# A change to a kernel

A Trainium2 kernel in raw Bass. Each change is traced through the code before it is run; then its result is given, and at the end why.

## The inputs

The reference program's inputs, by name, type and shape:

~~~text
x: float32 [2, 2048, 512]
itok_B_0_15: int32 [2]
itok_B_0_7: int32 [2]
L0_cond_down_W: float32 [128, 512]
L0_cond_down_b: float32 [128]
L0_cond_up_W: float32 [512, 128]
L0_cond_up_b: float32 [512]
L0_cond_expert_W: float32 [16, 128, 128]
L0_cond_expert_b: float32 [16, 128]
L0_cond_domain_emb: float32 [16, 128]
L0_cond_ln_gamma: float32 [512]
L0_cond_ln_beta: float32 [512]
L1_cond_Wi: float32 [8, 512, 2048]
L1_cond_bi: float32 [8, 2048]
L1_cond_Wo: float32 [8, 2048, 512]
L1_cond_bo: float32 [8, 512]
L1_cond_gamma: float32 [8, 512]
L1_cond_beta: float32 [8, 512]
~~~

## The kernel

This version passes the check below. Parts that the changes do not touch are left out, as marked.

~~~python
from contextlib import ExitStack
import concourse.bass as bass
from concourse import mybir
ALU = mybir.AluOpType
ACT = mybir.ActivationFunctionType
F32 = mybir.dt.float32
F32R = mybir.dt.float32r
I32 = mybir.dt.int32
P = 128
BATCH, SEQ, D = 2, 2048, 512
A = 128
FF = 2048
E0, E1 = 16, 8
EPS0, EPS1 = 1e-5, 1e-12
TOK = 512
SUB = TOK // P
HALF = TOK // 2
KD = D // P
CH = FF // P
BLK = 32
TILES = BATCH * SEQ // TOK
PER_BATCH = SEQ // TOK
# ... lines 23 to 29 stand in the diff
    with ExitStack() as ctx:
        def sb(name, shape, dt=F32):
            return ctx.enter_context(nc.sbuf_tensor(name, shape, dt))
        def sem(name):
            return ctx.enter_context(nc.semaphore(name))
        w_raw = sb("w_raw", [P, CH, 2, D])
        wi = sb("wi", [P, WI_RING, 2, KD, P], F32R)
        wo = sb("wo", [P, WO_RING, 2, D], F32R)
        x1t = [sb(f"x1t{i}", [P, 2, KD, TOK], F32R) for i in range(2)]
        rows = sb("rows", [P, 2, SUB, D])
        h = sb("h", [P, H_RING, 2, TOK], F32R)
        xt_raw = sb("xt_raw", [P, KD, TOK])
        xt = sb("xt", [P, 2, 2, TOK], F32R)
# ... lines 43 to 56 stand in the diff
        vec0 = sb("vec0", [P, 2, D])
# ... lines 58 to 69 stand in the diff
        warm = sb("warm", [P, 1])
        neghalf = sb("neghalf", [P, 1])
        stats = [sb(f"stats{i}", [P, SUB, 6]) for i in range(2)]
        mv = [sb(f"mv{i}", [P, SUB, 2]) for i in range(2)]
        var = [sb(f"var{i}", [P, SUB]) for i in range(2)]
        rstd = [sb(f"rstd{i}", [P, SUB]) for i in range(2)]
        ps_h = ctx.enter_context(nc.psum_tensor("ps_h", [P, 2, TOK], F32))
        acc = ctx.enter_context(nc.psum_tensor("acc", [P, SUB, D], F32))
        ps0 = ctx.enter_context(nc.psum_tensor("ps0", [P, 2, TOK], F32))
# ... lines 79 to 85 stand in the diff
            return slice(j % 2 * 2, j % 2 * 2 + 2)
        def h_slot(t, c):
            return x1t[0][:, :, c - CH + 2, :] if t == TILES - 1 and c >= CH - 2 else h[:, c % H_RING, :, :]
        def wo_slot(t, c):
            return x1t[0][:, :, c - CH + KD, :] if t == TILES - 1 and c >= CH - 2 else wo[:, c % WO_RING, :, :]
        def hidden_bank(t, c):
# ... lines 92 to 105 stand in the diff
        xt_landed = sem("xt_landed")
        rows_landed = [sem(f"rows_landed{s}") for s in range(SUB)]
        w_landed = [sem(f"w_landed{c}") for c in range(CH)]
        y_stored = [sem(f"y_stored{s}") for s in range(SUB)]
        idx_ready = sem("idx_ready")
# ... lines 111 to 117 stand in the diff
        wi_hi, wi_lo = sem("wi_hi"), sem("wi_lo")
        wo_hi, wo_lo = sem("wo_hi"), sem("wo_lo")
        mm1_done, mm2_done = sem("mm1_done"), sem("mm2_done")
        gelu_done, h_split = sem("gelu_done"), sem("h_split")
        sum_ready = [sem("sum0_ready"), sem("sum1_ready")]
# ... lines 123 to 129 stand in the diff
        xb_ready = sem("xb_ready")
        stats_ready = [sem("stats0_ready"), sem("stats1_ready")]
        stats_seen = [sem("stats0_seen"), sem("stats1_seen")]
# ... lines 133 to 139 left out
        def wait(eng, s, value):
            if not isinstance(value, int) or value > 0:
                eng.wait_ge(s, value)
        def ahead(t, bt, bu, c):
            return (t, bt, c) if c < CH else (t + 1, bu, c - CH)
        def for_tiles(tile):
            for t in range(TILES):
                tile(t, t % 2, t // PER_BATCH, (t + 1) // PER_BATCH if t + 1 < TILES else None)
        block = ctx.enter_context(nc.Block())
# ... lines 149 to 172 stand in the diff
            e1 = [sp.value_load(idx[0:1, 1, b:b + 1], min_val=0, max_val=E1 - 1) for b in range(BATCH)]
# ... lines 174 to 193 stand in the diff
                sp.wait_ge(xb_ready, s + 1)
# ... lines 195 to 201 stand in the diff
                sp.dma_start(out_d[t, s, :, :], rows[:, parity, s, :]).then_inc(y_stored[s], 16)
            def load_rows(u, s, parity):
                sp.wait_ge(y_stored[s], 16 * (u - 1))
                sp.dma_start(rows[:, parity, s, :], x_d[u, s, :, :]).then_inc(rows_landed[s], 16)
# ... lines 206 to 214 left out
            for t in range(1, TILES - 1):
                turn(t, t % 2, t + 2 < TILES)
                if t % PER_BATCH == PER_BATCH - 1:
                    for c in range(CH):
                        sp.wait_ge(wi_lo, CH * t + c + 1)
                        sp.wait_ge(wo_lo, CH * t + c + 1)
# ... lines 221 to 225 left out
            for s in range(SUB):
                sp.wait_ge(y_stored[s], 16 * TILES)
        @block.gpsimd
# ... lines 229 to 237 stand in the diff
                pool.wait_ge(wi_hi, CH * t + c + 1)
                slot = wi[:, c % WI_RING, :, :, :]
                pool.tensor_tensor(slot[:, 1], w_raw[:, c, 0, :].rearrange("p (k i) -> p k i", k=KD),
                                   slot[:, 0].bitcast(F32), ALU.subtract).then_inc(wi_lo, 1)
            def wo_rest(t, c):
                pool.wait_ge(wo_hi, CH * t + c + 1)
                slot = wo_slot(t, c)
                pool.tensor_tensor(slot[:, 1], w_raw[:, c, 1, :], slot[:, 0].bitcast(F32),
                                   ALU.subtract).then_inc(wo_lo, 1)
# ... lines 247 to 250 left out
            def add_up_bias(u, bu, s, parity):
                pool.wait_ge(rows_landed[s], 16 * (u + 1))
                pool.sem_inc(rows_seen, 1)
                r = rows[:, parity, s, :]
                pool.tensor_tensor(r, r, up_b[:, bu, :], ALU.add).then_inc(xb_ready, 1)
            def add_out_bias(u, bu, s, parity):
                pool.wait_ge(turned, SUB * u + s + 1)
                pool.sem_inc(turned_seen, 1)
# ... lines 259 to 298 stand in the diff
                for c in range(CH):
                    if more or c + WI_AHEAD < CH:
# ... lines 301 to 309 stand in the diff
                        else:
                            inverse_root(1, t - 1, c - 1)
                    if more and c in NORM_AT:
                        inverse_root(0, t + 1, NORM_AT.index(c))
                    if more or c + WO_AHEAD < CH:
                        wo_rest(*ahead(t, bt, bu, c + WO_AHEAD)[::2])
# ... lines 316 to 319 left out
                    if isinstance(t, int) and t == 0 and c == CH - 1:
                        pool.wait_ge(up_b_ready, 2)
                        pool.wait_ge(ffn_landed[1], 16)
# ... lines 323 to 327 left out
        def _(act):
            act.dma_start(down_raw[:, :], down_d).then_inc(down_landed, 16)
            for j in (0, 1):
# ... lines 331 to 348 stand in the diff
                act.activation(ps0[:, 0, :], ps0[:, 0, :], ACT.Gelu, bias=down_b).then_inc(hid_hi, 1)
# ... lines 350 to 361 stand in the diff
            def wo_round(t, bt, c):
                act.wait_ge(w_landed[c], 16 * (bt + 1))
                if t == TILES - 1 and c >= CH - 2:
                    act.wait_ge(mm1_done, CH * t)
                else:
                    wait(act, mm2_done, SUB * (CH * t + c - WO_RING + 1))
                act.activation(wo_slot(t, c)[:, 0, :], w_raw[:, c, 1, :], ACT.Copy).then_inc(wo_hi, 1)
            def gelu(t, c, parity):
# ... lines 370 to 374 left out
                act.wait_ge(mm1_done, CH * t + c + 1)
                bias = bi[:, 0, c:c + 1] if first else bi_now[:, parity, c:c + 1]
# ... lines 377 to 425 stand in the diff
            xt_round(1, 1)
            for c in range(EARLY):
                gelu(0, c, 0)
            copy_bias(1, ps0[:, 1, :])
            def tile(t, parity, bt, bu):
# ... lines 431 to 451 left out
        def _(dve):
            steps = [0]
            def step(ins):
# ... lines 455 to 460 stand in the diff
            step(dve.tensor_tensor(ids[:, 3, :], ids[:, 1, :], ids[:, 2, :], ALU.add))
            dve.tensor_scalar(idx[:, 1, :], ids[:, 3, :], 0.0, float(E1 - 1), ALU.max, ALU.min).then_inc(idx_ready, 1)
            is_valid, is_not = flags[:, 0:BATCH], flags[:, BATCH:2 * BATCH]
            step(dve.tensor_scalar(is_valid, ids[:, 0, :], 0.0, None, ALU.is_ge))
            step(dve.tensor_scalar(is_not, ids[:, 0, :], float(E0), None, ALU.is_lt))
            step(dve.tensor_tensor(is_valid, is_valid, is_not, ALU.mult))
            dve.tensor_scalar(is_not, is_valid, -1.0, 1.0, ALU.mult, ALU.add).then_inc(flags_ready, 1)
            def split(dst_hi, dst_lo, src):
                step(dve.tensor_copy(dst_hi, src))
                step(dve.tensor_tensor(dst_lo, src, dst_hi.bitcast(F32), ALU.subtract))
# ... lines 471 to 497 stand in the diff
                    dve.bn_stats(stats[blk][:, s, :], part(s)).then_inc(stats_ready[blk], 1)
                for s in subs:
                    dve.wait_ge(stats_ready[blk], SUB * t + s + 1)
                    dve.sem_inc(stats_seen[blk], 1)
                    dve.bn_aggr(mv[blk][:, s, :], stats[blk][:, s, :]).then_inc(mv_ready[blk], 1)
                for s in subs:
                    dve.wait_ge(mv_ready[blk], SUB * t + s + 1)
                    dve.tensor_scalar(var[blk][:, s:s + 1], mv[blk][:, s, 1:2], eps, None,
                                      ALU.add).then_inc(var_ready[blk], 1)
                for s in subs:
                    dve.scalar_tensor_tensor(out=part(s), in0=part(s), scalar=mv[blk][:, s, 0:1], in1=gamma,
                                             op0=ALU.subtract, op1=ALU.mult).then_inc(centered[blk], 1)
                for s in subs:
                    dve.wait_ge(centered[blk], SUB * t + s + 1)
                    dve.wait_ge(rstd_ready[blk], SUB * t + s + 1)
                    dve.scalar_tensor_tensor(out=row(s), in0=part(s), scalar=rstd[blk][:, s:s + 1], in1=beta,
                                             op0=ALU.mult, op1=ALU.add).then_inc(done, 1)
            def adapter_sum(u, s, parity, bank):
                r = rows[:, parity, s, :]
                dve.wait_ge(up_done, SUB * u + s + 1)
                dve.wait_ge(xb_ready, SUB * u + s + 1)
                dve.tensor_tensor(bank, bank, r, ALU.add).then_inc(sum_ready[0], 1)
            def adapter_rows(u, subs, parity, bank):
                normalize(0, u, subs, bank, lambda s: rows[:, parity, s, :], g0, be0, EPS0, x1_ready)
            def turn_blocks(u, s, parity):
                dve.wait_ge(x1_ready, SUB * u + s + 1)
                for q in range(P // BLK):
                    for g in range(P // BLK):
                        src = chunks(rows[q * BLK:(q + 1) * BLK, parity, s, :])[:, :, g * BLK:(g + 1) * BLK]
                        dst = chunks(ps0[g * BLK:(g + 1) * BLK, s % 2, :])[:, :, q * BLK:(q + 1) * BLK]
                        last = dve.transpose(dst, src)
                last.then_inc(turned, 1)
            def x1t_rest(u, s, parity):
                dve.wait_ge(x1t_hi, SUB * u + s + 1)
                part = x1t[parity][:, :, :, s * P:(s + 1) * P]
                dve.tensor_tensor(part[:, 1], chunks(ps0[:, s % 2, :]), part[:, 0].bitcast(F32),
                                  ALU.subtract).then_inc(x1t_split, 1)
            def h_rest(t, c):
                dve.wait_ge(gelu_done, CH * t + c + 1)
                dve.tensor_tensor(h_slot(t, c)[:, 1, :], hidden_bank(t, c), h_slot(t, c)[:, 0, :].bitcast(F32),
                                  ALU.subtract).then_inc(h_split, 1)
            def take_acc(t, s, parity):
# ... lines 540 to 546 left out
                dve.tensor_tensor(to, acc[:, s, :], r, ALU.add).then_inc(sum_ready[1], 1)
# ... lines 548 to 551 left out
            def last_stats(s):
                t = TILES - 1
                dve.wait_ge(sum_ready[1], SUB * t + s + 1)
                dve.bn_stats(stats[1][:, s, :], acc[:, s, :]).then_inc(stats_ready[1], 1)
# ... lines 556 to 558 left out
                dve.tensor_scalar(var[1][:, s:s + 1], mv[1][:, s, 1:2], EPS1, None, ALU.add).then_inc(var_ready[1], 1)
            def last_center(s):
                dve.scalar_tensor_tensor(out=acc[:, s, :], in0=acc[:, s, :], scalar=mv[1][:, s, 0:1],
                                         in1=vec1[:, BATCH - 1, 1, :], op0=ALU.subtract,
                                         op1=ALU.mult).then_inc(centered[1], 1)
            def last_scale(s):
                t = TILES - 1
                dve.wait_ge(centered[1], SUB * t + s + 1)
# ... lines 567 to 597 stand in the diff
                dve.wait_ge(sum_ready[0], s + 1)
                dve.bn_stats(stats[0][:, s, :], acc[:, s, :]).then_inc(stats_ready[0], 1)
            def first_var(s):
# ... lines 601 to 603 left out
                dve.tensor_scalar(var[0][:, s:s + 1], mv[0][:, s, 1:2], EPS0, None, ALU.add).then_inc(var_ready[0], 1)
            def first_center(s):
                dve.scalar_tensor_tensor(out=acc[:, s, :], in0=acc[:, s, :], scalar=mv[0][:, s, 0:1], in1=g0,
                                         op0=ALU.subtract, op1=ALU.mult).then_inc(centered[0], 1)
            def first_scale(s):
                dve.wait_ge(centered[0], s + 1)
                dve.wait_ge(rstd_ready[0], s + 1)
                dve.scalar_tensor_tensor(out=rows[:, 0, s, :], in0=acc[:, s, :], scalar=rstd[0][:, s:s + 1], in1=be0,
                                         op0=ALU.mult, op1=ALU.add).then_inc(x1_ready, 1)
# ... lines 613 to 630 stand in the diff
            adapter_sum(0, 3, 0, acc_part(3))
            first_scale(2)
# ... lines 633 to 643 left out
            def tile(t, parity, bt, bu):
                more = bu is not None
                for c in range(CH):
# ... lines 647 to 649 left out
                    if more and c == 0:
                        dve.tensor_copy(bi_now[:, 1 - parity, :], bi[:, bu, :]).then_inc(bi_now_ready, 1)
# ... lines 652 to 655 left out
                    if c == 9 and isinstance(t, int) and t == 0:
                        dve.wait_ge(bi_landed[1], 16)
                        for b in range(BATCH):
                            dve.wait_ge(ffn_landed[b], 16)
# ... lines 660 to 679 left out
        def _(pe):
            def three(out, left, right, start, stop):
                pe.matmul(out, left[0], right[0], start=start, stop=False)
                pe.matmul(out, left[0], right[1], start=False, stop=False)
                return pe.matmul(out, left[1], right[0], start=False, stop=stop)
            def up_products(bank, c, parity, a, b):
                for k in range(KD):
                    last = three(bank[:, a:b], [wi[:, c % WI_RING, i, k, :] for i in (0, 1)],
                                 [x1t[parity][:, i, k, a:b] for i in (0, 1)], k == 0, k == KD - 1)
                return last
            def up_layer(t, c, parity):
# ... lines 691 to 694 left out
                wait(pe, h_split, n - 1)
                up_products(ps_h[:, c % 2, :], c, parity, 0, TOK).then_inc(mm1_done, 1)
# ... lines 697 to 699 left out
            def down_layer(t, c):
# ... lines 701 to 703 left out
                first = isinstance(t, int) and t == 0 and c == 0
                for s in (2, 3, 0, 1) if first else range(SUB):
                    if first and s < 2:
                        pe.wait_ge(h_split, s + 3)
                    elif c == 0:
# ... lines 709 to 745 stand in the diff
                pe.wait_ge(x1t_hi, s + 1)
                for k in range(KD):
                    for i in (0, 1):
                        pe.matmul(bank[:, at], wi[:, 0, i, k, :], x1t[0][:, 0, k, at], start=k + i == 0, stop=False)
                pe.wait_ge(x1t_split, s + 1)
# ... lines 751 to 763 stand in the diff
                    last = pe.transpose(ps0[:, s % 2, k * P:(k + 1) * P], rows[:, 0, s, k * P:(k + 1) * P], ident[:, :])
# ... lines 765 to 811 stand in the diff
                    early = isinstance(t, int) and t == 0 and c + 2 < EARLY
                    if early:
# ... lines 814 to 823 left out
                    if c == 4 and isinstance(t, int) and t == 0:
                        pe.wait_ge(fold_split, 2)
                    if more and c in UP_AT:
# ... lines 827 to 829 left out
                        if s == 1 and isinstance(t, int) and t == 0:
                            pe.wait_ge(up_b_ready, 2)
# ... lines 832 to 845 left out
def kernel(x, itok_B_0_15, itok_B_0_7, L0_cond_down_W, L0_cond_down_b, L0_cond_up_W, L0_cond_up_b,
# ... lines 847 to 852 left out
    wi = np.asarray(L1_cond_Wi).reshape(E1, KD, P, CH, P).transpose(0, 3, 2, 1, 4).reshape(E1, CH, P, 1, D)
    wo = np.asarray(L1_cond_Wo).reshape(E1, CH, P, 1, D)
    arrays = {
        "xT": x.reshape(TILES, TOK, KD, P).transpose(0, 3, 2, 1),
        "x": x.reshape(TILES, SUB, P, D),
# ... lines 858 to 867 stand in the diff
        "bi": np.asarray(L1_cond_bi).reshape(E1, CH, P).transpose(0, 2, 1),
        "vec1": np.stack([np.asarray(L1_cond_bo), np.asarray(L1_cond_gamma),
                          np.asarray(L1_cond_beta)], axis=1).reshape(E1, 1, 3, D),
# ... lines 871 to 881 left out
~~~

## The check

Each version is built for the chip and then run in the instruction-level simulator with its race detector on. The run must end, and the outputs must be finite and agree with the reference within bounds. A version can fail by a data race, a semaphore race, a deadlock, NaN or inf, wrong values, a read of memory that it has not written, or a refusal by the build. The simulator fills memory that was never written with NaN and refuses most reads of bytes that still belong to an earlier tile.

## Change 1, to the kernel above

~~~diff
--- before.py
+++ after.py
@@ -23,7 +23,7 @@
 WI_AHEAD, WO_AHEAD = 4, 2
 WI_RING, WO_RING, H_RING = 4, 4, 4
 UP_AT, NORM_AT, TURN_AT, SPLIT_AT = (4, 6, 8, 10), (5, 7, 9, 11), (6, 8, 10, 12), (7, 9, 11, 13)
-WARM = (4, 1, 4)
+WARM = (4, 2)
 EARLY = 4
 LATE = 6
 def adapter_ffn(nc, xT_d, x_d, ids_d, down_d, upW_d, exp_d, vec0_d, w_d, bi_d, vec1_d, out_d):
@@ -43,14 +43,15 @@
         hid = sb("hid", [P, 2, TOK], F32R)
         down_w = sb("down_w", [P, 2, KD, A], F32R)
         up_w = sb("up_w", [P, 2, D], F32R)
-        exp_w = sb("exp_w", [P, 2, A], F32R)
+        exp_t = w_raw[:, CH - 1, 0, 0:A]
+        exp_w = [w_raw[:, CH - 1, 0, (1 + b) * A:(2 + b) * A] for b in range(BATCH)]
         exp_b = sb("exp_b", [P, 2, P], F32R)
         fold_w = sb("fold_w", [P, BATCH, 2, D], F32R)
         bi_now = sb("bi_now", [P, 2, CH])
         down_raw = sb("down_raw", [P, D])
         up_raw = rows[:, 1, 0, :]
-        exp_raw = sb("exp_raw", [P, BATCH, A + 3])
-        down_b = exp_raw[:, 0, A + 2:A + 3]
+        exp_raw = sb("exp_raw", [P, BATCH, 2 * A + 3])
+        down_b = exp_raw[:, 0, A:A + 1]
         exp_off = [fold_w[:, b, 1, 0:A] for b in range(BATCH)]
         ident = sb("ident", [P, P])
         up_b = sb("up_b", [P, BATCH, D])
@@ -58,12 +59,11 @@
         g0, be0 = vec0[:, 0, :], vec0[:, 1, :]
         vec1 = sb("vec1", [P, BATCH, 3, D])
         bi = sb("bi", [P, BATCH, CH])
-        hid_b = sb("hid_b", [P, 1])
+        hid_b = sb("hid_b", [P, BATCH])
         flags = sb("flags", [1, 2 * BATCH])
         ones = rows[:, 1, 1, 0:P]
-        one_row = rows[:, 1, 2, :]
         up_b_raw = rows[:, 1, 3, :]
-        fold_copy = rows[:, 1, 0, :]
+        fold_copy = [rows[:, 1, 1 + b, :] for b in range(BATCH)]
         valid = sb("valid", [P, 3, BATCH])
         ids = sb("ids", [1, 4, BATCH], I32)
         idx = sb("idx", [1, 2, BATCH], I32)
@@ -79,7 +79,11 @@
         def xt_part(u, k):
             return xt[:, k % 2, :, :]
         def fold_bank(b):
-            return ps_h[:, b, :]
+            return ps0[:, 0, :] if b else ps_h[:, 1, :]
+        def first_gelu(s):
+            return w_raw[:, CH - 1, 1, s * P:(s + 1) * P]
+        def first_expert(s):
+            return w_raw[:, CH - 2, 0, s * P:(s + 1) * P]
         def half(j):
             return slice(j // 2 * HALF, (j // 2 + 1) * HALF)
         def pair(j):
@@ -92,14 +96,17 @@
             return acc[:, c - 2, :] if isinstance(t, int) and t == 0 and c in (2, 3) else ps_h[:, c % 2, :]
         ids_landed = sem("ids_landed")
         exp_hi, exp_off_ready, act_step = sem("exp_hi"), sem("exp_off_ready"), sem("act_step")
-        first_split = sem("first_split")
+        ones_ready, exp_t_ready, hid_b_ready = sem("ones_ready"), sem("exp_t_ready"), sem("hid_b_ready")
+        hid_first, mid_done, mid_ready = sem("hid_first"), sem("mid_done"), sem("mid_ready")
         valid_ready = sem("valid_ready")
         flags_ready, flags_spread = sem("flags_ready"), sem("flags_spread")
         down_landed, up_landed, up_b_landed = sem("down_landed"), sem("up_landed"), sem("up_b_landed")
-        up_b_spread, up_b_wide, bias_copied = sem("up_b_spread"), sem("up_b_wide"), sem("bias_copied")
+        bias_copied = sem("bias_copied")
         fold_copied = sem("fold_copied")
         exp_landed = [sem(f"exp_landed{b}") for b in range(BATCH)]
-        vec0_landed = sem("vec0_landed")
+        fold_exp_landed = sem("fold_exp_landed")
+        gamma_landed, beta_landed = sem("gamma_landed"), sem("beta_landed")
+        wi_first = [sem(f"wi_first{c}") for c in range(EARLY)]
         bi_landed = [sem(f"bi_landed{b}") for b in range(BATCH)]
         ffn_landed = [sem(f"ffn_landed{b}") for b in range(BATCH)]
         xt_first = [sem(f"xt_first{k}") for k in range(KD)]
@@ -111,7 +118,7 @@
         setup_step = sem("setup_step")
         const_ready = sem("const_ready")
         down_w_ready = sem("down_w_ready")
-        up_w_hi, up_w_ready = sem("up_w_hi"), sem("up_w_ready")
+        up_w_ready = sem("up_w_ready")
         exp_w_ready, exp_b_ready = sem("exp_w_ready"), sem("exp_b_ready")
         fold_done, fold_hi, fold_split = sem("fold_done"), sem("fold_hi"), sem("fold_split")
         bias_done, up_b_ready = sem("bias_done"), sem("up_b_ready")
@@ -123,7 +130,6 @@
         xt_hi, xt_split = sem("xt_hi"), sem("xt_split")
         down_done = sem("down_done")
         up_done, turned = sem("up_done"), sem("turned")
-        half_hi, half_split = sem("half_hi"), sem("half_split")
         hid_hi, hid_split = sem("hid_hi"), sem("hid_split")
         bi_now_ready = sem("bi_now_ready")
         rows_seen, turned_seen = sem("rows_seen"), sem("turned_seen")
@@ -149,24 +155,22 @@
         @block.sync
         def _(sp):
             sp.dma_start(ids[:, 0:2, :], ids_d.rearrange("p (i b) -> p i b", b=BATCH)).then_inc(ids_landed, 16)
-            sp.wait_ge(const_ready, 4)
-            sp.dma_start(one_row[0:1, :], vec0_d[0:1, 0, :]).then_inc(up_b_landed, 16)
+            sp.wait_ge(idx_ready, 1)
+            e0 = [sp.value_load(idx[0:1, 0, b:b + 1], min_val=0, max_val=E0 - 1) for b in range(1)]
+            sp.dma_start(exp_raw[:, 0, 0:A + 3], exp_d[e0[0], :, 0:A + 3]).then_inc(exp_landed[0], 16)
+            sp.dma_start(up_b_raw, vec0_d[:, 0, :]).then_inc(up_b_landed, 16)
             sp.dma_start(up_raw, upW_d).then_inc(up_landed, 16)
-            sp.wait_ge(idx_ready, 1)
-            def load_exp(b):
-                e = sp.value_load(idx[0:1, 0, b:b + 1], min_val=0, max_val=E0 - 1)
-                sp.dma_start(exp_raw[:, b, :], exp_d[e, :, :]).then_inc(exp_landed[b], 16)
             def first_xt(j):
                 sp.dma_start(xt_raw[:, pair(j), half(j)], xT_d[0, :, pair(j), half(j)]).then_inc(xt_first[j], 16)
             def first_rows(s):
                 sp.dma_start(rows[:, 0, s, :], x_d[0, s, :, :]).then_inc(rows_landed[s], 16)
-            load_exp(0)
             first_rows(0)
             first_rows(1)
+            sp.dma_start(vec0[:, 0, :], vec0_d[:, 1, :]).then_inc(gamma_landed, 16)
             first_xt(2)
             first_xt(3)
-            load_exp(1)
-            sp.dma_start(vec0[:, :, :], vec0_d[:, 1:3, :]).then_inc(vec0_landed, 16)
+            sp.dma_start(vec0[:, 1, :], vec0_d[:, 2, :]).then_inc(beta_landed, 16)
+            sp.dma_start(exp_raw[:, 0, A + 3:], exp_d[e0[0], :, A + 3:]).then_inc(fold_exp_landed, 16)
             first_rows(2)
             first_rows(3)
             sp.wait_ge(idx_ready, 2)
@@ -174,20 +178,31 @@
             def load_w(b, c):
                 sp.dma_start(w_raw[:, c, :, :], w_d[e1[b], c, :, :, :]).then_inc(w_landed[c], 16)
             def load_ffn(b):
+                sp.dma_start(vec1[:, b, :, :], vec1_d[e1[b], :, :, :].to_broadcast([P, 3, D])).then_inc(ffn_landed[b], 16)
+            for c in range(EARLY):
+                sp.dma_start(w_raw[:, c, 0, :], w_d[e1[0], c, :, 0, :]).then_inc(wi_first[c], 16)
+            e01 = sp.value_load(idx[0:1, 0, 1:2], min_val=0, max_val=E0 - 1)
+            sp.dma_start(exp_raw[:, 1, A + 1:], exp_d[e01, :, A + 1:]).then_inc(exp_landed[1], 16)
+            for b in range(BATCH):
                 sp.dma_start(bi[:, b, :], bi_d[e1[b], :, :]).then_inc(bi_landed[b], 16)
-                sp.dma_start(vec1[:, b, :, :], vec1_d[e1[b], :, :, :].to_broadcast([P, 3, D])).then_inc(ffn_landed[b], 16)
-            load_w(0, 0)
-            load_w(0, 1)
-            load_w(0, 2)
-            load_w(0, 3)
+            for c in (0, 1):
+                sp.dma_start(w_raw[:, c, 1, :], w_d[e1[0], c, :, 1, :]).then_inc(w_landed[c], 16)
+            sp.wait_ge(down_done, KD)
+            sp.dma_start(xt_raw[:, :, :], xT_d[1, :, :, :]).then_inc(xt_landed, 16)
+            for c in range(2, EARLY):
+                sp.dma_start(w_raw[:, c, 1, :], w_d[e1[0], c, :, 1, :]).then_inc(w_landed[c], 16)
+            for c in range(EARLY, 8):
+                load_w(0, c)
             load_ffn(0)
-            sp.wait_ge(xt_split, KD)
-            sp.dma_start(xt_raw[:, :, :], xT_d[1, :, :, :]).then_inc(xt_landed, 16)
-            for c in range(4, CH):
+            for c in range(8, CH - 2):
+                load_w(0, c)
+            sp.wait_ge(up_done, SUB)
+            sp.wait_ge(fold_done, BATCH)
+            for c in (CH - 2, CH - 1):
                 load_w(0, c)
             sp.wait_ge(up_w_ready, 1)
             sp.wait_ge(valid_ready, 1)
-            sp.wait_ge(up_b_wide, 1)
+            sp.wait_ge(fold_done, 2)
             sp.wait_ge(up_b_ready, 2)
             sp.wait_ge(fold_split, 2)
             for s in range(SUB):
@@ -195,7 +210,7 @@
                 sp.dma_start(rows[:, 1, s, :], x_d[1, s, :, :]).then_inc(rows_landed[s], 16)
             load_ffn(1)
             def load_xt(u):
-                sp.wait_ge(xt_split, KD * u)
+                sp.wait_ge(xt_split, KD * (u - 1))
                 sp.dma_start(xt_raw[:, :, :], xT_d[u, :, :, :]).then_inc(xt_landed, 16)
             def store_y(t, s, parity):
                 sp.wait_ge(y_ready, SUB * t + s + 1)
@@ -229,9 +244,7 @@
         def _(pool):
             pool.memset(ident[:, :], 0.0).then_inc(const_ready, 1)
             pool.memset(neghalf[:, :], -0.5).then_inc(const_ready, 1)
-            pool.memset(ones, 1.0).then_inc(const_ready, 1)
-            pool.memset(one_row, 0.0).then_inc(const_ready, 1)
-            pool.wait_ge(const_ready, 4)
+            pool.wait_ge(const_ready, 2)
             pool.affine_select(out=ident[:, :], in_=ident[:, :], compare_op=ALU.not_equal, fill=1.0, base=0,
                                pattern=[[-1, P]], channel_multiplier=1).then_inc(const_ready, 1)
             def wi_rest(t, c):
@@ -259,40 +272,46 @@
                 r = rows[:, parity, s, :]
                 pool.tensor_tensor(r, r, vec1[:, bu, 0, :], ALU.add).then_inc(res_ready, 1)
             pool.wait_ge(valid_ready, 1)
+            pool.wait_ge(const_ready, 3)
             for b in range(BATCH):
                 pool.tensor_scalar(exp_off[b], ident[:, :], valid[:, 1, b:b + 1], None, ALU.mult).then_inc(exp_off_ready, 1)
-            def first_rest(j):
-                pool.wait_ge(xt_hi, j + 1)
-                part = x1t[1][:, :, pair(j), half(j)]
-                pool.tensor_tensor(part[:, 1], xt_raw[:, pair(j), half(j)], part[:, 0].bitcast(F32),
-                                   ALU.subtract).then_inc(xt_split, 1)
             def add_raw_bias(s):
                 pool.wait_ge(rows_landed[s], 16)
                 pool.sem_inc(rows_seen, 1)
+                pool.wait_ge(xb_ready, s)
                 r = rows[:, 0, s, :]
                 pool.tensor_tensor(r, r, up_b_raw, ALU.add).then_inc(xb_ready, 1)
             def up_bias(b):
                 pool.wait_ge(bias_copied, b + 1)
                 pool.tensor_tensor(up_b[:, b, :], up_b[:, b, :], up_b_raw, ALU.add).then_inc(up_b_ready, 1)
-            pool.wait_ge(up_b_wide, 1)
-            add_raw_bias(0)
+            def expert_weights(b):
+                pool.wait_ge(exp_hi, b + 1)
+                pool.wait_ge(exp_off_ready, b + 1)
+                pool.tensor_tensor(exp_w[b], exp_w[b], exp_off[b].bitcast(F32),
+                                   ALU.add).then_inc(exp_w_ready, 1)
+            def fold_rest(b):
+                pool.wait_ge(fold_copied, b + 1)
+                pool.tensor_tensor(fold_w[:, b, 1, :], fold_copy[b], fold_w[:, b, 0, :].bitcast(F32),
+                                   ALU.subtract).then_inc(fold_split, 1)
+            pool.wait_ge(up_b_landed, 16)
             add_raw_bias(1)
-            first_rest(2)
-            first_rest(3)
             inverse_root(0, 0, 0)
-            up_bias(0)
-            pool.wait_ge(up_b_ready, 1)
-            add_up_bias(0, 0, 2, 0)
+            add_raw_bias(2)
+            expert_weights(0)
             inverse_root(0, 0, 1)
             wi_rest(0, 0)
             wi_rest(0, 1)
-            add_up_bias(0, 0, 3, 0)
+            add_raw_bias(3)
+            expert_weights(1)
             wi_rest(0, 2)
             inverse_root(0, 0, 2)
             wi_rest(0, 3)
             inverse_root(0, 0, 3)
             wo_rest(0, 0)
             wo_rest(0, 1)
+            up_bias(0)
+            fold_rest(0)
+            fold_rest(1)
             pool.wait_ge(ffn_landed[0], 16)
             def tile(t, parity, bt, bu):
                 more = bu is not None
@@ -301,9 +320,6 @@
                         wi_rest(*ahead(t, bt, bu, c + WI_AHEAD)[::2])
                     if c == 1 and isinstance(t, int) and t == 0:
                         up_bias(1)
-                        pool.wait_ge(fold_copied, 1)
-                        pool.tensor_tensor(fold_w[:, 1, 1, :], fold_copy, fold_w[:, 1, 0, :].bitcast(F32),
-                                           ALU.subtract).then_inc(fold_split, 1)
                     if c in (1, 2, 3, 4):
                         if isinstance(t, int) and t == 0:
                             add_out_bias(0, 0, c - 1, 0)
@@ -331,18 +347,24 @@
                 act.dma_start(xt_raw[:, pair(j), half(j)], xT_d[0, :, pair(j), half(j)]).then_inc(xt_first[j], 16)
             act.wait_ge(const_ready, 2)
             act.activation(warm[:, :], neghalf[:, :], ACT.Gelu)
-            def first_round(j):
-                act.wait_ge(xt_first[j], 16)
-                act.activation(x1t[1][:, 0, pair(j), half(j)], xt_raw[:, pair(j), half(j)], ACT.Copy).then_inc(xt_hi, 1)
             def xt_round(u, k):
                 act.wait_ge(xt_landed, 16 * u)
                 act.wait_ge(down_done, KD * u + k - 1)
                 act.activation(xt_part(u, k)[:, 0], xt_raw[:, k, :], ACT.Copy).then_inc(xt_hi, 1)
-            def first_hidden(j, done):
-                act.wait_ge(down_done, j + 2)
-                act.activation(hid[:, 0, half(j)], ps0[:, j // 2, half(j)], ACT.Gelu, bias=down_b)
-                act.activation(ps0[:, j // 2, half(j)], ps0[:, j // 2, half(j)], ACT.Gelu,
-                               bias=down_b).then_inc(done, 1)
+            def hidden_bias(b):
+                act.wait_ge(valid_ready, 1)
+                act.wait_ge(exp_landed[b], 16)
+                act.activation(hid_b[:, b:b + 1], exp_raw[:, b, A + 1:A + 2], ACT.Identity, scale=valid[:, 0, b:b + 1],
+                               bias=exp_raw[:, b, A + 2:A + 3]).then_inc(hid_b_ready, 1)
+            def first_hidden(s):
+                act.wait_ge(down_done, s // 2 * 2 + 2)
+                act.activation(first_gelu(s), ps0[:, s // 2, s * P:(s + 1) * P], ACT.Gelu,
+                               bias=down_b).then_inc(hid_first, 1)
+            def first_mid(s):
+                act.wait_ge(hid_b_ready, 1)
+                act.wait_ge(mid_done, s + 1)
+                act.activation(first_expert(s), ps_h[:, s % 2, 0:P], ACT.Identity,
+                               bias=hid_b[:, 0:1]).then_inc(mid_ready, 1)
             def hidden(u):
                 act.wait_ge(down_done, KD * (u + 1))
                 act.activation(hid[:, 0, :], ps0[:, 0, :], ACT.Gelu, bias=down_b)
@@ -350,12 +372,16 @@
             def fold_round(b):
                 act.wait_ge(fold_done, b + 1)
                 act.activation(fold_w[:, b, 0, :], fold_bank(b), ACT.Copy).then_inc(fold_hi, 1)
+                act.activation(fold_copy[b], fold_bank(b), ACT.Copy).then_inc(fold_copied, 1)
             def x1t_round(u, s, parity):
                 act.wait_ge(turned, SUB * u + s + 1)
                 act.activation(x1t[parity][:, 0, :, s * P:(s + 1) * P],
                                ps0[:, s % 2, :].rearrange("p (k i) -> p k i", k=KD), ACT.Copy).then_inc(x1t_hi, 1)
             def wi_round(t, bt, c):
-                act.wait_ge(w_landed[c], 16 * (bt + 1))
+                if isinstance(t, int) and t == 0 and c < EARLY:
+                    act.wait_ge(wi_first[c], 16)
+                else:
+                    act.wait_ge(w_landed[c], 16 * (bt + 1))
                 wait(act, mm1_done, CH * t + c - WI_RING + 1)
                 act.activation(wi[:, c % WI_RING, 0, :, :],
                                w_raw[:, c, 0, :].rearrange("p (k i) -> p k i", k=KD), ACT.Copy).then_inc(wi_hi, 1)
@@ -377,49 +403,46 @@
                 bank = hidden_bank(t, c)
                 act.activation(h_slot(t, c)[:, 0, :], bank, ACT.Gelu, bias=bias)
                 act.activation(bank, bank, ACT.Gelu, bias=bias).then_inc(gelu_done, 1)
-            def expert_round(b):
+            def expert_scale(b, landed):
                 act.wait_ge(valid_ready, 1)
-                act.wait_ge(exp_landed[b], 16)
-                wait(act, fold_done, b)
-                act.activation(exp_w[:, 0, :], exp_raw[:, b, 0:A], ACT.Identity,
+                act.wait_ge(landed, 16)
+                act.activation(exp_w[b], exp_raw[:, b, A + 3:], ACT.Identity,
                                scale=valid[:, 0, b:b + 1]).then_inc(exp_hi, 1)
             def expert_bias(b):
                 wait(act, bias_done, b)
-                act.activation(hid_b[:, :], exp_raw[:, b, A:A + 1], ACT.Identity, scale=valid[:, 0, b:b + 1],
-                               bias=exp_raw[:, b, A + 1:A + 2]).then_inc(act_step, 1)
-                act.wait_ge(act_step, 2 * b + 1)
-                act.activation(exp_b[:, 0, :], hid_b[:, :].to_broadcast([P, P]), ACT.Copy).then_inc(act_step, 1)
-                act.wait_ge(act_step, 2 * b + 2)
+                act.wait_ge(hid_b_ready, b + 1)
+                act.activation(exp_b[:, 0, :], hid_b[:, b:b + 1].to_broadcast([P, P]), ACT.Copy).then_inc(act_step, 1)
+                act.wait_ge(act_step, b + 1)
                 act.activation(exp_b[:, 1, :], exp_b[:, 0, :].bitcast(F32), ACT.Identity, scale=-1.0,
-                               bias=hid_b[:, :]).then_inc(exp_b_ready, 1)
+                               bias=hid_b[:, b:b + 1]).then_inc(exp_b_ready, 1)
             def copy_bias(b, bank):
                 act.wait_ge(bias_done, b + 1)
                 act.activation(up_b[:, b, :], bank, ACT.Copy).then_inc(bias_copied, 1)
-            first_round(0)
-            act.wait_ge(up_landed, 16)
-            act.activation(up_w[:, 0, :], up_raw, ACT.Copy).then_inc(up_w_hi, 1)
-            first_round(1)
-            expert_round(0)
+            hidden_bias(0)
+            first_hidden(0)
+            first_hidden(1)
+            first_mid(0)
+            first_mid(1)
             expert_bias(0)
-            first_hidden(0, half_hi)
+            first_hidden(2)
+            first_hidden(3)
+            first_mid(2)
+            first_mid(3)
+            expert_scale(0, fold_exp_landed)
+            x1t_round(0, 0, 0)
+            wi_round(0, 0, 0)
+            wi_round(0, 0, 1)
+            wi_round(0, 0, 2)
+            x1t_round(0, 1, 0)
             fold_round(0)
-            expert_round(1)
-            first_round(2)
-            first_round(3)
-            copy_bias(0, acc[:, 3, :])
-            first_hidden(2, hid_hi)
-            wi_round(0, 0, 0)
-            x1t_round(0, 0, 0)
-            wi_round(0, 0, 1)
+            wi_round(0, 0, 3)
+            hidden_bias(1)
+            expert_scale(1, exp_landed[1])
             fold_round(1)
-            act.wait_ge(up_w_ready, 1)
-            act.activation(fold_copy, fold_bank(1), ACT.Copy).then_inc(fold_copied, 1)
-            x1t_round(0, 1, 0)
-            wi_round(0, 0, 2)
-            wi_round(0, 0, 3)
+            copy_bias(0, ps0[:, 1, :])
+            expert_bias(1)
             for c in range(WO_AHEAD):
                 wo_round(0, 0, c)
-            expert_bias(1)
             x1t_round(0, 2, 0)
             x1t_round(0, 3, 0)
             xt_round(1, 0)
@@ -455,6 +478,7 @@
                 steps[0] += 1
                 ins.then_inc(setup_step, 1)
                 dve.wait_ge(setup_step, steps[0])
+            dve.memset(ones, 1.0).then_inc(ones_ready, 1)
             dve.wait_ge(ids_landed, 16)
             dve.tensor_scalar(idx[:, 0, :], ids[:, 0, :], 0.0, float(E0 - 1), ALU.max, ALU.min).then_inc(idx_ready, 1)
             step(dve.tensor_scalar(ids[:, 2, :], ids[:, 1, :], 0.0, float(E1), ALU.is_lt, ALU.mult))
@@ -471,27 +495,14 @@
             def chunks(a, n=KD):
                 return a.rearrange("p (k i) -> p k i", k=n)
             def xt_rest(u, k):
-                dve.wait_ge(xt_hi, KD * u + k + 1)
+                dve.wait_ge(xt_hi, KD * (u - 1) + k + 1)
                 part = xt_part(u, k)
                 dve.tensor_tensor(part[:, 1], xt_raw[:, k, :], part[:, 0].bitcast(F32),
                                   ALU.subtract).then_inc(xt_split, 1)
-            def first_rest(j):
-                dve.wait_ge(xt_hi, j + 1)
-                part = x1t[1][:, :, pair(j), half(j)]
-                dve.tensor_tensor(part[:, 1], xt_raw[:, pair(j), half(j)], part[:, 0].bitcast(F32),
-                                  ALU.subtract).then_inc(first_split, 1)
-            def first_hid_rest(j, ready, done):
-                dve.wait_ge(ready, 1)
-                dve.tensor_tensor(hid[:, 1, half(j)], ps0[:, j // 2, half(j)], hid[:, 0, half(j)].bitcast(F32),
-                                  ALU.subtract).then_inc(done, 1)
             def hid_rest(u):
-                dve.wait_ge(hid_hi, u + 1)
+                dve.wait_ge(hid_hi, u)
                 dve.tensor_tensor(hid[:, 1, :], ps0[:, 0, :], hid[:, 0, :].bitcast(F32),
                                   ALU.subtract).then_inc(hid_split, 1)
-            def fold_rest(b):
-                dve.wait_ge(fold_hi, b + 1)
-                dve.tensor_tensor(fold_w[:, b, 1, :], fold_bank(b), fold_w[:, b, 0, :].bitcast(F32),
-                                  ALU.subtract).then_inc(fold_split, 1)
             def normalize(blk, t, subs, part, row, gamma, beta, eps, done):
                 for s in subs:
                     dve.wait_ge(sum_ready[blk], SUB * t + s + 1)
@@ -567,31 +578,24 @@
                 dve.wait_ge(rstd_ready[1], SUB * t + s + 1)
                 dve.scalar_tensor_tensor(out=rows[:, 1, s, :], in0=acc[:, s, :], scalar=rstd[1][:, s:s + 1],
                                          in1=vec1[:, BATCH - 1, 2, :], op0=ALU.mult, op1=ALU.add).then_inc(y_ready, 1)
-            def expert_rest(b):
-                dve.scalar_tensor_tensor(out=exp_w[:, 1, :], in0=exp_raw[:, b, 0:A], scalar=valid[:, 0, b:b + 1],
-                                         in1=exp_w[:, 0, :].bitcast(F32), op0=ALU.mult,
-                                         op1=ALU.subtract).then_inc(exp_w_ready, 1)
             dve.wait_ge(down_landed, 16)
             step(dve.tensor_copy(down_w[:, 0, :, :], chunks(down_raw[:, :])))
             dve.tensor_tensor(down_w[:, 1, :, :], chunks(down_raw[:, :]), down_w[:, 0, :, :].bitcast(F32),
                               ALU.subtract).then_inc(down_w_ready, 1)
             dve.wait_ge(flags_spread, 1)
             dve.tensor_copy(valid[:, 0:2, :], ps0[:, 1, 0:2 * BATCH].rearrange("p (i b) -> p i b", b=BATCH)).then_inc(valid_ready, 1)
-            dve.wait_ge(up_b_spread, 1)
-            dve.tensor_copy(up_b_raw, acc[:, 0, :]).then_inc(up_b_wide, 1)
-            first_rest(0)
-            dve.wait_ge(up_w_hi, 1)
+            dve.wait_ge(exp_landed[0], 16)
+            dve.wait_ge(exp_off_ready, 1)
+            dve.wait_ge(valid_ready, 1)
+            dve.scalar_tensor_tensor(out=exp_t, in0=exp_raw[:, 0, 0:A], scalar=valid[:, 0, 0:1],
+                                     in1=exp_off[0].bitcast(F32), op0=ALU.mult, op1=ALU.add).then_inc(exp_t_ready, 1)
+            dve.wait_ge(up_landed, 16)
+            step(dve.tensor_copy(up_w[:, 0, :], up_raw))
             dve.tensor_tensor(up_w[:, 1, :], up_raw, up_w[:, 0, :].bitcast(F32), ALU.subtract).then_inc(up_w_ready, 1)
-            first_rest(1)
-            dve.wait_ge(exp_hi, 1)
-            dve.wait_ge(valid_ready, 1)
-            expert_rest(0)
-            dve.wait_ge(first_split, 2)
-            dve.sem_inc(xt_split, 2)
-            first_hid_rest(0, half_hi, half_split)
-            fold_rest(0)
-            dve.wait_ge(exp_hi, 2)
-            expert_rest(1)
+            dve.wait_ge(up_b_landed, 16)
+            dve.wait_ge(rows_landed[0], 16)
+            dve.sem_inc(rows_seen, 1)
+            dve.tensor_tensor(rows[:, 0, 0, :], rows[:, 0, 0, :], up_b_raw, ALU.add).then_inc(xb_ready, 1)
             def acc_part(s):
                 return acc[:, s, :]
             def first_stats(s):
@@ -613,18 +617,18 @@
             adapter_sum(0, 0, 0, acc_part(0))
             first_stats(0)
             first_var(0)
-            dve.wait_ge(vec0_landed, 16)
+            dve.wait_ge(gamma_landed, 16)
             first_center(0)
             adapter_sum(0, 1, 0, acc_part(1))
+            dve.wait_ge(beta_landed, 16)
             first_scale(0)
             first_stats(1)
             first_var(1)
             first_center(1)
-            first_hid_rest(2, hid_hi, hid_split)
             first_scale(1)
             x1t_rest(0, 0, 0)
+            adapter_sum(0, 2, 0, acc_part(2))
             x1t_rest(0, 1, 0)
-            adapter_sum(0, 2, 0, acc_part(2))
             first_stats(2)
             first_var(2)
             first_center(2)
@@ -709,37 +713,37 @@
                         wait(pe, sum_ready[1], SUB * (t - 1) + s + 1)
                     down_product(t, c, s)
             def adapter_down(u, k):
-                pe.wait_ge(xt_split, KD * u + k + 1)
+                pe.wait_ge(xt_split, KD * (u - 1) + k + 1)
                 if k == 0:
                     pe.wait_ge(x1t_split, SUB * u - 1)
                 three(ps0[:, 0, :], [down_w[:, i, k, :] for i in (0, 1)], [xt_part(u, k)[:, i] for i in (0, 1)],
                       k == 0, k == KD - 1).then_inc(down_done, 1)
             def first_down(j):
-                if j < 2:
-                    pe.wait_ge(first_split, j + 1)
-                else:
-                    pe.wait_ge(xt_split, j + 1)
+                if j == 0:
+                    pe.wait_ge(down_landed, 16)
+                pe.wait_ge(xt_first[j], 16)
                 for k in (j % 2 * 2, j % 2 * 2 + 1):
-                    last = three(ps0[:, j // 2, half(j)], [down_w[:, i, k, :] for i in (0, 1)],
-                                 [x1t[1][:, i, k, half(j)] for i in (0, 1)], k == 0, k == KD - 1)
+                    last = pe.matmul(ps0[:, j // 2, half(j)], down_raw[:, k * A:(k + 1) * A], xt_raw[:, k, half(j)],
+                                     start=k == 0, stop=k == KD - 1)
                 last.then_inc(down_done, 1)
+            def first_mid(s):
+                pe.wait_ge(exp_t_ready, 1)
+                pe.wait_ge(hid_first, s + 1)
+                wait(pe, mid_ready, s - 1)
+                pe.matmul(ps_h[:, s % 2, 0:P], exp_t, first_gelu(s), start=True, stop=True).then_inc(mid_done, 1)
+            def first_up(s):
+                pe.wait_ge(up_landed, 16)
+                pe.wait_ge(mid_ready, s + 1)
+                pe.matmul(acc[:, s, :], first_expert(s), up_raw, start=True, stop=True).then_inc(up_done, 1)
             def fold_product(b):
                 pe.wait_ge(exp_w_ready, b + 1)
-                pe.wait_ge(exp_off_ready, b + 1)
+                pe.wait_ge(up_landed, 16)
+                pe.matmul(fold_bank(b), exp_w[b], up_raw, start=True, stop=True).then_inc(fold_done, 1)
+            def bias_product(b, bank):
+                pe.wait_ge(exp_b_ready, b + 1)
                 pe.wait_ge(up_w_ready, 1)
-                three(fold_bank(b), [exp_w[:, i, :] for i in (0, 1)], [up_w[:, i, :] for i in (0, 1)], True, False)
-                pe.matmul(fold_bank(b), exp_off[b], up_w[:, 0, :], start=False, stop=False)
-                pe.matmul(fold_bank(b), exp_off[b], up_w[:, 1, :], start=False, stop=True).then_inc(fold_done, 1)
-            def bias_product(b, bank, alone=True):
-                pe.wait_ge(exp_b_ready, b + 1)
-                return three(bank, [exp_b[:, i, :] for i in (0, 1)], [up_w[:, i, :] for i in (0, 1)], True, alone)
-            def first_up():
-                pe.wait_ge(fold_hi, 1)
-                pe.wait_ge(half_split, 1)
-                for i in (0, 1):
-                    pe.matmul(acc[:, 0, :], hid[:, i, 0:P], fold_w[:, 0, 0, :], start=False, stop=False)
-                pe.wait_ge(fold_split, 1)
-                pe.matmul(acc[:, 0, :], hid[:, 0, 0:P], fold_w[:, 0, 1, :], start=False, stop=True).then_inc(up_done, 1)
+                three(bank, [exp_b[:, i, :] for i in (0, 1)], [up_w[:, i, :] for i in (0, 1)],
+                      True, True).then_inc(bias_done, 1)
             def first_early(s):
                 bank, at = ps_h[:, 0, :], slice((s - 1) * P, (s + 1) * P)
                 pe.wait_ge(wi_lo, 1)
@@ -751,13 +755,10 @@
                 for k in range(KD):
                     last = pe.matmul(bank[:, at], wi[:, 0, 0, k, :], x1t[0][:, 1, k, at], start=False, stop=k == KD - 1)
                 return last
-            def adapter_up(u, bu, s, bank, alone=True):
-                if isinstance(u, int) and u == 0 and s < 2:
-                    pe.wait_ge(half_split, 1)
-                else:
-                    pe.wait_ge(hid_split, u + 1)
+            def adapter_up(u, bu, s, bank):
+                pe.wait_ge(hid_split, u)
                 three(bank, [hid[:, i, s * P:(s + 1) * P] for i in (0, 1)],
-                      [fold_w[:, bu, i, :] for i in (0, 1)], alone, True).then_inc(up_done, 1)
+                      [fold_w[:, bu, i, :] for i in (0, 1)], True, True).then_inc(up_done, 1)
             def turn(s):
                 pe.wait_ge(x1_ready, s + 1)
                 for k in range(KD):
@@ -765,47 +766,48 @@
                 last.then_inc(turned, 1)
             def keep_warm(n, bank):
                 for _ in range(n):
-                    pe.matmul(bank[:, 0:P], ident[:, :], ident[:, :], start=True, stop=True)
+                    pe.matmul(bank[:, 0:P], ones, ones, start=True, stop=True)
             def early_products(c, s):
                 pe.wait_ge(wi_lo, c + 1)
                 return up_products(hidden_bank(0, c), c, 0, (s - 1) * P, (s + 1) * P)
-            pe.wait_ge(const_ready, 5)
+            pe.wait_ge(ones_ready, 1)
             keep_warm(WARM[0], ps_h[:, 1, :])
             pe.wait_ge(flags_ready, 1)
             pe.matmul(ps0[:, 1, 0:2 * BATCH], ones[0:1, :], flags[:, :], start=True, stop=True).then_inc(flags_spread, 1)
             keep_warm(WARM[1], ps_h[:, 1, :])
-            pe.wait_ge(up_b_landed, 16)
-            pe.matmul(acc[:, 0, :], ones, one_row, start=True, stop=True).then_inc(up_b_spread, 1)
-            keep_warm(WARM[2], ps_h[:, 1, :])
-            pe.wait_ge(down_w_ready, 1)
+            pe.wait_ge(const_ready, 3)
             first_down(0)
             first_down(1)
-            fold_product(0)
-            pe.wait_ge(up_b_wide, 1)
-            bias_product(0, acc[:, 0, :], alone=False)
-            first_up()
-            bias_product(0, acc[:, 1, :], alone=False)
-            adapter_up(0, 0, 1, acc[:, 1, :], alone=False)
-            bias_product(0, acc[:, 3, :]).then_inc(bias_done, 1)
+            first_mid(0)
+            first_mid(1)
+            first_up(0)
+            first_up(1)
+            pe.wait_ge(valid_ready, 1)
             first_down(2)
             first_down(3)
+            first_mid(2)
+            first_mid(3)
             turn(0)
-            fold_product(1)
-            adapter_up(0, 0, 2, acc[:, 2, :])
+            first_up(2)
+            pe.wait_ge(mid_ready, SUB)
+            fold_product(0)
             turn(1)
-            pe.wait_ge(bias_copied, 1)
-            adapter_up(0, 0, 3, acc[:, 3, :])
+            first_up(3)
             first_early(1)
             pe.wait_ge(fold_copied, 1)
-            for c in range(1, EARLY - 1):
-                early_products(c, 1)
+            early_products(1, 1)
+            fold_product(1)
+            bias_product(0, ps0[:, 1, :])
+            early_products(2, 1)
+            pe.wait_ge(fold_copied, 2)
             turn(2)
+            pe.wait_ge(bias_copied, 1)
             turn(3)
             early_products(EARLY - 1, 1)
             first_early(SUB - 1).then_inc(mm1_done, 1)
             for c in range(1, EARLY):
                 early_products(c, SUB - 1).then_inc(mm1_done, 1)
-            bias_product(1, ps0[:, 1, :]).then_inc(bias_done, 1)
+            bias_product(1, ps0[:, 1, :])
             def tile(t, parity, bt, bu):
                 more = bu is not None
                 for c in range(CH):
@@ -858,10 +860,11 @@
         "ids": np.concatenate([np.asarray(itok_B_0_15), np.asarray(itok_B_0_7)]).reshape(1, 2 * BATCH),
         "down": np.asarray(L0_cond_down_W).reshape(A, KD, P).transpose(2, 1, 0).reshape(P, KD * A),
         "up_w": np.asarray(L0_cond_up_W).T,
-        "exp": np.concatenate([np.asarray(L0_cond_expert_W),
+        "exp": np.concatenate([np.asarray(L0_cond_expert_W).transpose(0, 2, 1),
+                               np.broadcast_to(np.asarray(L0_cond_down_b).reshape(1, A, 1), (E0, A, 1)),
                                np.asarray(L0_cond_expert_b).reshape(E0, A, 1),
                                np.asarray(L0_cond_domain_emb).reshape(E0, A, 1),
-                               np.broadcast_to(np.asarray(L0_cond_down_b).reshape(1, A, 1), (E0, A, 1))], axis=2),
+                               np.asarray(L0_cond_expert_W)], axis=2),
         "vec0": np.broadcast_to(np.stack([np.asarray(L0_cond_up_b), np.asarray(L0_cond_ln_gamma),
                                           np.asarray(L0_cond_ln_beta)]).reshape(1, 3, D), (P, 3, D)),
         "w": np.concatenate([wi, wo], axis=3),
~~~

### Trace

1. Hunks in order.
 - `WARM` becomes two entries.
 - `exp_w` leaves its own tensor; `exp_t` and `exp_w[b]` are columns of `w_raw[:, CH-1, 0]`. `exp_raw` widens to 2A+3, `hid_b` to BATCH columns, `fold_copy` becomes `rows[:,1,1]` and `rows[:,1,2]`, and `one_row` goes.
 - `fold_bank` is now `ps_h[:,1]` and `ps0[:,0]`; `first_gelu` and `first_expert` lie in `w_raw` chunks 15 and 14.
 - Semaphores are renamed or added: `wi_first`, `mid_done`, `hid_first`, `gamma_landed` and others.
 - SP loads are reordered and split. `load_xt` waits `KD*(u-1)`.
 - Pool, ACT, DVE and PE prologues are rewritten: tile 0 takes down, expert and up as plain fp32 matmuls. `hid_*` and `xt_*` counts drop by one tile.
 - The host packs `exp` as W transposed, down_b, expert_b, domain_emb, W.

2. Space. Old `exp_w` held 2·128·4 = 1024 bytes. `exp_raw` goes from 2·131·4 = 1048 to 2·259·4 = 2072, which is +1024. `hid_b` gains 4 bytes. The listed tensors sum to roughly 227,520 bytes against 229,376 for 224 KiB, with the net change 4 bytes from a version that built. PSUM stays 2+4+2 = 8 banks. No refusal from space.

3. Algebra of tile 0. `exp_t` = Wᵀ·valid + identity·not-valid. `pe.matmul(ps_h.., exp_t, first_gelu(s))` gives exp_tᵀ @ gelu = W @ gelu, [A, 128]. ACT adds `hid_b[:,0:1]` = valid·expert_b + domain_emb, taken from columns A+1 and A+2, which agree with the new packing. `first_up` gives midᵀ @ up. The former path was geluᵀ @ (Wᵀ up) plus the bias row; equal. The up bias is `up_b_raw`, now a full `[P, D]` DMA of the already broadcast `vec0_d[:, 0, :]`, added once to each of the four row blocks: DVE for s=0, Pool for 1, 2, 3. `down_b` at column A also agrees, and `down_raw[:, k*A:(k+1)*A]` matches the `(P, KD*A)` host layout. `fold_product` multiplies `exp_w[b]` (untransposed W plus off) by `up_raw`.

4. Borrowed `w_raw` bytes. Could the weight DMA for chunks 14 and 15 land on them early? SP issues those only after `sp.wait_ge(up_done, SUB)` and `sp.wait_ge(fold_done, BATCH)`. `first_up(s)` waits `mid_ready`, which follows `mid_done`, so reads of `exp_t`, `first_gelu` and `first_expert` all precede `up_done` = 4; reads of `exp_w` precede `fold_done` = 2. `range(8, CH - 2)` stops at 13.

5. Borrowed `rows[:,1]`. `ones` (block 1) is overwritten by `fold_copy[0]` after `fold_done` = 1, which PE reaches after both `keep_warm` calls and the flags matmul. `up_raw` is read by `first_up`, `fold_product` and DVE. SP reloads the blocks after `up_w_ready`, `fold_done` 2, `up_b_ready` 2, `fold_split` 2 and `xb_ready` s+1. Every reader has a wait there.

6. `exp_off[b]` sits in `fold_w[:, b, 1]`, which `fold_rest(b)` overwrites. DVE reads `exp_off[0]` for `exp_t`. PE waited `exp_t_ready` before `first_mid(0)`, far ahead of `fold_product(0)`, and `fold_copied` 1 follows `fold_done` 1. Pool's own read for `exp_w[1]` precedes `exp_w_ready` 2, hence `fold_done` 2.

7. PSUM banks.
 - `ps0[:,1]` cols 0:4 are read by DVE for `valid`; PE has `pe.wait_ge(valid_ready, 1)` before `first_down(2)`, which uses bank 1.
 - `first_down(0)` and `(1)` accumulate k=0..3 in bank 0; ACT waits `down_done` 2 for s=0,1 and 4 for s=2,3.
 - `first_mid(2)` reuses `ps_h[:,0]` after `mid_ready` ≥ 1, and s=3 reuses bank 1 after ≥ 2.
 - `turn(0)` into `ps0[:,0]` and `turn(1)` into `ps0[:,1]` follow `first_mid(3)`, which saw `hid_first` 4.
 - `fold_product(0)` into `ps_h[:,1]` comes after `mid_ready` 4; `early_products(1,1)` in that bank after `fold_copied` 1.
 - `fold_product(1)` in `ps0[:,0]` and `bias_product(0)` in `ps0[:,1]` come after `first_early(1)`, whose waits include `x1t_hi` 2 and `x1t_split` 2.
 - `turn(2)` follows `fold_copied` 2, `turn(3)` follows `bias_copied` 1.
 - `early_products(2,1)` uses `acc[:,0]`; PE waited `x1_ready` 1, raised after the last DVE read.
 - `bias_product(1)` follows `first_early(3)`, which saw `x1t_split` 4.

8. Does `fold_round`'s first activation lack cover, since only `fold_copied` on the second is waited for? The ScalarE queue is strict FIFO in the Trainium skill's PSUM page. Queue order alone is not completion, but both activations read the same bank on one engine, the increment is on the later one, and the Gelu pair in `gelu` has its h_slot read by DVE on the same kind of later increment. A stage pipeline finishing in order supports this; the skill does not state a completion rule for ScalarE in words. This is residual risk, small.

9. Deadlock walk. ACT: `hidden_bias(0)`, hidden 0,1, mid 0,1, hidden 2,3, mid 2,3, `expert_scale(0)`, then `x1t_round(0,0)`. PE reaches `turn(0)` after `first_mid(3)`; it needs `x1_ready` 1, thus `rstd_ready` 1 from Pool, whose earlier waits are `up_b_landed` and `xb_ready` 1 from DVE. Pool's `expert_weights(0)` needs `exp_hi` 1, available. `turn(1)` needs `inverse_root(0,0,1)`, next on Pool. `adapter_sum(0,3)` needs `xb_ready` 4, raised before `expert_weights(1)`. That one waits `exp_hi` 2: ACT must pass `turned` 2 and `fold_done` 1, both reached, then `exp_landed[1]`, issued by SP without earlier blocking. `fold_product(1)` needs `exp_w_ready` 2 and `wi_lo` 2. `early_products(2,1)` needs `wi_lo` 3, right after on Pool. `turn(2)` needs `rstd_ready` 3, the next item. No cycle; DVE lines 633 to 643 are left out.

10. Removed waits. Pool lost `pool.wait_ge(up_b_ready, 1)` between `up_bias(0)` and `add_up_bias`. Is the tile-1 read of `up_b[:,0]` then unordered? `add_up_bias(1, ..)` waits `rows_landed[s]` 32, and SP issues that DMA only after `sp.wait_ge(up_b_ready, 2)`. The lost `vec0_landed` wait is replaced by `gamma_landed` before `first_center(0)` and `beta_landed` before `first_scale(0)`.

11. Shared semaphores. `xb_ready` is now raised by DVE and Pool; `add_raw_bias` waits `xb_ready` ≥ s before its own increment, so DVE's is always first. `rows_seen` is raised by both without order (Pool raises it before its `xb_ready` wait). No printed line waits for it; a wait for the full 4 or more needs all of them, while a wait for 1 would be ambiguous. The printed row reload uses `xb_ready`.

12. Counts. `xt_hi`/`xt_split` start at u=1: `xt_rest` waits 4(u-1)+k+1, `adapter_down` the same, `load_xt(2)` waits 4. `down_done` still gains 4 in tile 0, so `xt_round` and `hidden` keep their numbers; the xt load for u=1 waits `down_done` 4, covering PE's reads of `xt_raw`. `hid_rest(1)` waits `hid_hi` 1, `adapter_up(1)` waits `hid_split` 1. `const_ready` totals 3. `wi_first` covers the Wi halves of chunks 0..3 and `w_landed` the Wo halves, one increment each.

13. Operands. fp32 with fp32 on both sides of each new matmul, N at most 512, outputs in single banks. Pool touches SBUF only. Expert columns of `exp_raw[:,1]` from A+1 on are loaded before use; columns 0..A of batch 1 are never read.

14. Weighing: no fault was met. The riskiest new access is the scratch in chunks 14 and 15 of `w_raw`, closed by `sp.wait_ge(up_done, SUB)` with `sp.wait_ge(fold_done, BATCH)`. The remainder is `rows_seen`, for which no waiter is printed. The forecast is a pass.

Verdict before the run: it passes the check (chance of passing: 77 in 100).

### Result

The version passed the check. It also gave the right result on a Trainium2 chip.

## Why change 1 passed

A near version failed with a data race:

~~~text
RaceCondition: Single-core race (core 0)
READ(ident) without proper synchronization with prior op WRITE(ident) which is Pool instruction #8, but this READ is only synchronized with Pool instructions through #6.
Prior Instruction I-500 :  PL TensorScalarAffineSelect out=[dt.float32@ident_set:[[128, 128], [1, 128]]] in=[R[Pool_val_1065353216_501], dt.float32@ident_set:[[128, 128], [1, 128]]] base=0 pattern=[[-1, 128]] channel_multiplier=1 compare_op=AluOpType.not_equal fill_value=nan  update:S[const_ready]++1
[cut]
~~~

From that version to this one:

~~~diff
--- before.py
+++ after.py
@@ -273,4 +273,5 @@
                 pool.tensor_tensor(r, r, vec1[:, bu, 0, :], ALU.add).then_inc(res_ready, 1)
             pool.wait_ge(valid_ready, 1)
+            pool.wait_ge(const_ready, 3)
             for b in range(BATCH):
                 pool.tensor_scalar(exp_off[b], ident[:, :], valid[:, 1, b:b + 1], None, ALU.mult).then_inc(exp_off_ready, 1)
~~~

The near version broke on `ident`. Pool's `affine_select` writes it and raises `const_ready` to 3; Pool's `exp_off` loop then reads it. Queue order does not cover that in the checker: the near version's message says the read is synchronized only "through #6", while the write is "Pool instruction #8". The printed part of the message does not name the reader. The repair does: the one added line is a Pool wait directly before the `exp_off` `tensor_scalar` loop, and PE has its own `pe.wait_ge(const_ready, 3)` before any remaining use of `ident`.

The kernel before the change had no such line on Pool. There `pe.wait_ge(const_ready, 5)` stood before the flags matmul (four memsets and the select make 5). `flags_spread`, then DVE's copy, then `valid_ready` carried that order back to Pool. Change 1 starts PE on `ones_ready` and moves its `const_ready` wait behind the flags matmul, so `valid_ready` no longer implies the select is done. `pool.wait_ge(const_ready, 3)` restores it: two memsets plus the select total 3, so 3 cannot be met early.

The deciding rule, a semaphore wait between these two Pool instructions, comes from the message and from the one line that cured it. The near version on a chip: not run.

The trace in hindsight. The decisive line was never reached: step 12 counts "`const_ready` totals 3", correctly, but no step follows `ident` from the select to `exp_off`. Step 10 lists removed waits and leaves out that PE's `const_ready` wait no longer precedes the flags matmul. Step 14 names the `w_raw` scratch as riskiest.

Step 9 is false in "issued by SP without earlier blocking": `sp.wait_ge(idx_ready, 1)` and `sp.wait_ge(idx_ready, 2)` come first, both met by DVE early. The same step gives `fold_product(1)` a need of "`wi_lo` 2"; that wait belongs to `early_products(1, 1)` ahead of it. Its list of Pool's waits before `inverse_root(0, 0, 0)` is also incomplete: `const_ready` 2, `valid_ready` 1, `const_ready` 3 and `rows_landed[1]` stand there too, so the step passes over the deciding wait itself. Its ACT order leaves out `expert_bias(0)` after `first_mid(1)`.

Step 8's ScalarE order and step 11's `rows_seen`, for which no waiter is printed, rested on a guess and left-out lines; the run raised no fault from either.

To carry over. When a prologue rewrite moves one engine's wait later, list what other engines got through it at second hand, as `valid_ready` once carried `const_ready` to Pool, and check that each such read, even on the writer's own Pool queue, is still ordered behind the write: by its own wait, by a chain of waits that still carries it, or by an explicit drain.
